# A change to a kernel

A Trainium2 kernel in Tile for eight cores. Each change is traced through the code before it is run; then its result is given, and at the end why.

## The inputs

From the reference program:

~~~python
kernel_name = 'mk_adaln_d1_jaxref_r4_48d38d'
~~~

The reference program's inputs, by name, type and shape, before any split over the cores:

~~~text
L0_attn_x: bfloat16 [4, 1024, 256]
L0_attn_w_qkv: bfloat16 [768, 256]
L0_attn_b_qkv: bfloat16 [768]
L0_attn_w_o: bfloat16 [256, 256]
L0_attn_b_o: bfloat16 [256]
L0_ffn_gate_weight: bfloat16 [32, 256]
L0_ffn_e_score_correction_bias: bfloat16 [32]
L0_ffn_experts_gate_up: bfloat16 [32, 256, 256]
L0_ffn_experts_down: bfloat16 [32, 256, 128]
L0_ffn_shared_gate_w: bfloat16 [256, 256]
L0_ffn_shared_up_w: bfloat16 [256, 256]
L0_ffn_shared_down_w: bfloat16 [256, 256]
L0_c: bfloat16 [4, 256]
L0_wmod: bfloat16 [256, 1536]
~~~

## The kernel

This version passes the check below.

~~~python
import concourse.tile as tile
from concourse import mybir, bass
AF = mybir.ActivationFunctionType
ALU = mybir.AluOpType
AX = mybir.AxisListType
BF = mybir.dt.bfloat16
F16 = mybir.dt.float16
F32 = mybir.dt.float32
F32R = mybir.dt.float32r
B8 = ("core_a", "core_b", "hbm")
def input_shard_spec():
    return {
        "L0_attn_x": (("core_a", "core_b"), None, None),
        "L0_attn_w_qkv": ("hbm", None),
        "L0_attn_b_qkv": ("hbm",),
        "L0_c": (("core_a", "core_b"), None),
    }
def kernel(tc, ins, outs):
    nc = tc.nc
    x_d = ins["L0_attn_x"]
    with (
        tc.sbuf_pool(name="cst", bufs=1) as cst,
        tc.sbuf_pool(name="wrk", bufs=2) as wrk,
        tc.psum_pool(name="psS", bufs=2) as psS,
        tc.psum_pool(name="psG", bufs=3) as psG,
        tc.psum_pool(name="psO", bufs=1) as psO,
        tc.tile_pool(name="drm", bufs=2, space=bass.MemoryType.DRAM) as drm,
    ):
        x_sb = cst.tile([128, 8, 256], BF, name="x_sb")
        xv = x_d[0].rearrange("(t p) d -> p t d", p=128)
        nc.scalar.dma_start(out=x_sb[:, 0:4, :], in_=xv[:, 0:4, :])
        nc.sync.dma_start(out=x_sb[:, 4:8, :], in_=xv[:, 4:8, :])
        c_col = cst.tile([128, 2], BF, name="c_col")
        nc.scalar.dma_start(out=c_col[:], in_=ins["L0_c"][0].rearrange("(k p) -> p k", p=128))
        wmod = cst.tile([128, 2, 1536], BF, name="wmod")
        wmv = ins["L0_wmod"][:].rearrange("(k p) n -> p k n", p=128)
        nc.sync.dma_start(out=wmod[:, :, 0:512], in_=wmv[:, :, 0:512])
        wqT = cst.tile([128, 2, 384], BF, name="wqT")
        nc.sync.dma_start_transpose(wqT[:], ins["L0_attn_w_qkv"][:])
        b_row = cst.tile([1, 384], BF, name="b_row")
        nc.gpsimd.dma_start(out=b_row[:], in_=ins["L0_attn_b_qkv"][:].rearrange("(o n) -> o n", o=1))
        nc.sync.dma_start(out=wmod[:, :, 512:1536], in_=wmv[:, :, 512:1536])
        bo_b = cst.tile([128, 256], BF, name="bo_b")
        nc.gpsimd.dma_start(out=bo_b[:], in_=ins["L0_attn_b_o"][:].rearrange("(o n) -> o n", o=1).broadcast_to([128, 256]))
        eb_b = cst.tile([128, 32], BF, name="eb_b")
        nc.gpsimd.dma_start(out=eb_b[:], in_=ins["L0_ffn_e_score_correction_bias"][:].rearrange("(o n) -> o n", o=1).broadcast_to([128, 32]))
        xo = cst.tile([128, 4, 256], BF, name="xo")
        pid = nc.gpsimd.partition_id()
        nc.gpsimd.dma_start(out=xo[:], in_=x_d[0, bass.ds((pid % 2) * 512, 512), :].rearrange("(k p) d -> p k d", p=128))
        woT = cst.tile([128, 2, 256], BF, name="woT")
        nc.sync.dma_start_transpose(woT[:], ins["L0_attn_w_o"][:])
        gtT = cst.tile([128, 2, 32], BF, name="gtT")
        nc.sync.dma_start_transpose(gtT[:], ins["L0_ffn_gate_weight"][:])
        guT = cst.tile([128, 2, 34 * 256], BF, name="guT")
        dnT = cst.tile([128, 34 * 256], BF, name="dnT")
        guf = ins["L0_ffn_experts_gate_up"][:].rearrange("e i h -> (e i) h")
        dnf = ins["L0_ffn_experts_down"][:].rearrange("e o i -> (e o) i")
        for e in range(2):
            nc.sync.dma_start_transpose(guT[:, :, (32 + e) * 256:(32 + e) * 256 + 128], ins["L0_ffn_shared_gate_w"][e * 128:(e + 1) * 128, :])
            nc.sync.dma_start_transpose(guT[:, :, (32 + e) * 256 + 128:(33 + e) * 256], ins["L0_ffn_shared_up_w"][e * 128:(e + 1) * 128, :])
        nc.sync.dma_start_transpose(dnT[:, 32 * 256:34 * 256].rearrange("p (a f) -> p a f", a=2), ins["L0_ffn_shared_down_w"][:])
        for q in range(4):
            nc.sync.dma_start_transpose(guT[:, :, q * 2048:(q + 1) * 2048], guf[q * 2048:(q + 1) * 2048, :])
            nc.sync.dma_start_transpose(dnT[:, q * 2048:(q + 1) * 2048].rearrange("p (a f) -> p a f", a=1), dnf[q * 2048:(q + 1) * 2048, :])
        nc.scalar.preload_act_table_set("natural_log_exp_and_others")
        idf = cst.tile([128, 128], F32, name="idf")
        nc.vector.memset(idf[:], 0.0)
        nc.gpsimd.affine_select(out=idf[:], in_=idf[:], pattern=[[-1, 128]], compare_op=ALU.not_equal, fill=1.0, base=0, channel_multiplier=1)
        wq = cst.tile([128, 2, 8, 32], F32R, name="wq")
        wk = cst.tile([128, 2, 8, 32], F32R, name="wk")
        wv = cst.tile([128, 2, 8, 16], F32R, name="wv")
        nc.gpsimd.memset(wk[:].bitcast(F32), 0.0)
        nc.gpsimd.memset(wq[:].bitcast(F32), 0.0)
        E = cst.tile([128, 128], BF, name="E")
        nc.vector.memset(E[:], 0.0)
        for i in range(4):
            nc.vector.memset(E[32 * i:32 * i + 16, 32 * i + 16:32 * i + 17], 1.0)
        ones = cst.tile([128, 128], BF, name="ones")
        nc.vector.memset(ones[:], 1.0)
        onesf = cst.tile([128, 1], F32, name="onesf")
        nc.vector.memset(onesf[:], 1.0)
        eps = cst.tile([128, 1], F32, name="eps")
        nc.vector.memset(eps[:], 1e-5)
        tiny = cst.tile([128, 1], F32, name="tiny")
        nc.vector.memset(tiny[:], 1e-19)
        mhalf = cst.tile([128, 1], F32, name="mhalf")
        nc.vector.memset(mhalf[:], -0.5)
        OY = psO.tile([128, 512], F32, name="OY")
        nc.vector.memset(OY[:], 0.0)
        Ov = OY[:, 0:136].rearrange("p (h r d) -> p h r d", h=2, r=4)
        Yv = OY[:, 256:512]
        br2 = cst.tile([1, 2, 8, 32], BF, name="br2")
        nc.gpsimd.memset(br2[:], 0.0)
        nc.gpsimd.memset(br2[:, 1, :, 16:17], -1.0)
        V = cst.tile([128, 8, 8, 17], F16, name="V")
        nc.gpsimd.memset(V[:, :, :, 16:17], 1.0)
        idb = cst.tile([128, 128], BF, name="idb")
        nc.gpsimd.tensor_copy(idb[:], idf[:])
        nidx = cst.tile([128, 32], F32, name="nidx")
        nc.gpsimd.iota(nidx[:], pattern=[[-1, 32]], base=0, channel_multiplier=0, allow_small_or_imprecise_dtypes=True)
        nc.gpsimd.tensor_scalar(nidx[:], nidx[:], 1e-30, 0.0, op0=ALU.mult, op1=ALU.add)
        ec = cst.tile([128, 2], F32, name="ec")
        nc.scalar.activation(ec[:], c_col[:], AF.Exp, scale=-1.0)
        nc.vector.tensor_scalar(ec[:], ec[:], 1.0, None, op0=ALU.add)
        nc.vector.reciprocal(ec[:], ec[:])
        nc.vector.tensor_tensor(ec[:], ec[:], c_col[:], op=ALU.mult)
        sc2 = cst.tile([128, 2, 2], BF, name="sc2")
        nc.vector.tensor_copy(sc2[:, :, 0], ec[:])
        nc.vector.tensor_tensor(sc2[:, :, 1], ec[:], sc2[:, :, 0], op=ALU.subtract)
        mcol = cst.tile([128, 8], F32, name="mcol")
        def mod_cols(g):
            pm = psG.tile([128, 512], F32, name="pm", tag="gu")
            for n in range(4):
                blk = 6 * g + n
                for k in range(2):
                    nc.tensor.matmul(pm[:, 2 * n:2 * n + 2], lhsT=wmod[:, k, blk * 128:(blk + 1) * 128], rhs=sc2[:, k, :], start=(k == 0), stop=(k == 1))
            mtmp = wrk.tile([128, 8], F32, name="mtmp")
            nc.vector.tensor_copy(mtmp[:], pm[:, :8])
            mt = mtmp[:].rearrange("p (n t) -> p n t", t=2)
            nc.vector.tensor_tensor(mcol[:, 4 * g:4 * g + 4], mt[:, :, 0], mt[:, :, 1], op=ALU.add)
            nc.vector.tensor_scalar(mcol[:, 4 * g + 2:4 * g + 4], mcol[:, 4 * g + 2:4 * g + 4], 1.0, None, op0=ALU.add)
        mod_cols(0)
        wqv = wqT[:].rearrange("p k (h c) -> p k h c", c=48)
        for k in range(2):
            nc.gpsimd.tensor_copy(wk[:, k, :, 0:16], wqv[:, k, :, 16:32])
        for k in range(2):
            nc.gpsimd.tensor_scalar(wq[:, k, :, 0:16], wqv[:, k, :, 0:16], 0.25, 0.0, op0=ALU.mult, op1=ALU.add)
        for k in range(2):
            nc.gpsimd.tensor_copy(wv[:, k, :, :], wqv[:, k, :, 32:48])
        brv = b_row[:].rearrange("o (h c) -> o h c", c=48)
        nc.gpsimd.tensor_scalar(br2[:, 0, :, 0:16], brv[:, :, 0:16], 0.25, 0.0, op0=ALU.mult, op1=ALU.add)
        nc.gpsimd.tensor_copy(br2[:, 1, :, 0:16], brv[:, :, 16:32])
        bv = cst.tile([1, 128], BF, name="bv")
        nc.gpsimd.tensor_copy(bv[:].rearrange("o (h c) -> o h c", c=16), brv[:, :, 32:48])
        pb = psG.tile([128, 512], F32, name="pb", tag="gu")
        for n in range(4):
            qk, qd = n // 2, n % 2
            nc.tensor.matmul(pb[:, n:n + 1], lhsT=br2[:, qk, qd * 4:qd * 4 + 4, :], rhs=ones[0:1, 0:1], start=True, stop=True)
        nc.tensor.matmul(pb[:, 4:5], lhsT=E[:], rhs=ones[:, 0:1], start=True, stop=True)
        bcol = cst.tile([128, 5], F32, name="bcol")
        nc.vector.tensor_copy(bcol[:], pb[:, :5])
        rmask = cst.tile([128, 1], F32, name="rmask")
        nc.vector.tensor_scalar(rmask[:], bcol[:, 4:5], 1.0 / 16, None, op0=ALU.mult)
        st = cst.tile([128, 8, 6], F32, name="st")
        mv = cst.tile([128, 8, 2], F32, name="mv")
        rstd = cst.tile([128, 8], F32, name="rstd")
        nmr = cst.tile([128, 8], F32, name="nmr")
        z = wrk.tile([128, 8, 256], F32, name="z", tag="big")
        E0 = wrk.tile([128, 4096], F32R, name="E0", tag="ev", bufs=1)
        hT = E0[:, 0:2048].rearrange("p (k n) -> p k n", k=2)
        early = [E0[:, 2048 + 512 * i:2560 + 512 * i].bitcast(F32) for i in range(4)]
        def ln_stats(hf):
            h4 = slice(4 * hf, 4 * hf + 4)
            for t in range(4 * hf, 4 * hf + 4):
                nc.vector.bn_stats(st[:, t, :], x_sb[:, t, :])
            for t in range(4 * hf, 4 * hf + 4):
                nc.vector.bn_aggr(mv[:, t, :], st[:, t, :])
            nc.scalar.activation(rstd[:, h4], mv[:, h4, 1], AF.Ln, bias=eps[:])
            nc.scalar.activation(rstd[:, h4], rstd[:, h4], AF.Exp, scale=-0.5)
            nc.vector.scalar_tensor_tensor(nmr[:, h4], in0=mv[:, h4, 0], scalar=-1.0, in1=rstd[:, h4], op0=ALU.mult, op1=ALU.mult)
        def ln_apply(hf):
            pz = psS.tile([128, 2, 512], F32, name="pz", tag="S")
            for i in range(4):
                t = 4 * hf + i
                if i % 2 == 0:
                    nc.scalar.activation(z[:, t, :], x_sb[:, t, :], AF.Identity, scale=rstd[:, t:t + 1], bias=nmr[:, t:t + 1])
                else:
                    nc.gpsimd.tensor_scalar(z[:, t, :], x_sb[:, t, :], rstd[:, t:t + 1], nmr[:, t:t + 1], op0=ALU.mult, op1=ALU.add)
                for k in range(2):
                    nc.tensor.transpose(pz[:, k, i * 128:(i + 1) * 128], z[:, t, k * 128:(k + 1) * 128], idf[:])
            sl = slice(hf * 512, hf * 512 + 512)
            nc.scalar.activation(hT[:, 0, sl], pz[:, 0, :], AF.Identity, scale=mcol[:, 2:3], bias=mcol[:, 0:1])
            nc.vector.tensor_scalar(hT[:, 1, sl], pz[:, 1, :], mcol[:, 3:4], mcol[:, 1:2], op0=ALU.mult, op1=ALU.add)
        ln_stats(0)
        ln_apply(0)
        ln_stats(1)
        ln_apply(1)
        KT = cst.tile([128, 2, 1024], F32R, name="KT")
        QT = cst.tile([128, 2, 1024], F32R, name="QT")
        hq = hT.rearrange("p k (s b a) -> p k a b s", b=2, a=8)
        def proj_k(qd, kmh, hf):
            sl = slice(hf * 512, hf * 512 + 512)
            pk = psG.tile([128, 512], F32, name="pk", tag="gu")
            for k in range(2):
                nc.tensor.matmul(pk[:], lhsT=wk[:, k, qd * 4:qd * 4 + 4, :], rhs=hT[:, k, sl], start=(k == 0), stop=(k == 1))
            if qd == 0:
                nc.scalar.activation(KT[:, qd, sl], pk[:], AF.Identity, bias=bcol[:, 2 + qd:3 + qd])
            else:
                nc.vector.tensor_scalar(KT[:, qd, sl], pk[:], bcol[:, 2 + qd:3 + qd], None, op0=ALU.add)
            nc.vector.tensor_reduce(kmh[:, 0, hf:hf + 1], KT[:, qd, sl], axis=AX.X, op=ALU.max)
            nc.vector.tensor_reduce(kmh[:, 1, hf:hf + 1], KT[:, qd, sl], axis=AX.X, op=ALU.min)
        def key_range(kmh):
            km = wrk.tile([128, 2], F32, name="km")
            nc.vector.tensor_tensor(km[:, 0:1], kmh[:, 0, 0:1], kmh[:, 0, 1:2], op=ALU.max)
            nc.vector.tensor_tensor(km[:, 1:2], kmh[:, 1, 0:1], kmh[:, 1, 1:2], op=ALU.min)
            nc.vector.tensor_tensor(km[:], km[:], km[:], op=ALU.mult)
            Ek = wrk.tile([128, 2, 128], BF, name="Ek")
            for i in range(2):
                nc.vector.tensor_scalar(Ek[:, i, :], E[:], km[:, i:i + 1], km[:, i:i + 1], op0=ALU.mult, op1=ALU.mult)
            return Ek
        def proj_q(qd, hf):
            pq = psG.tile([128, 512], F32, name="pq", tag="gu")
            for r2 in range(2):
                o = pq[:].rearrange("p (a b s) -> p a b s", a=4, b=2)[:, :, r2, :]
                for k in range(2):
                    nc.tensor.matmul(o, lhsT=wq[:, k, qd * 4:qd * 4 + 4, :], rhs=hq[:, k, hf * 4:hf * 4 + 4, r2, :], start=(k == 0), stop=(k == 1))
            q_sb = early[hf]
            nc.scalar.activation(q_sb, pq[:], AF.Identity, bias=bcol[:, qd:qd + 1])
            q2 = wrk.tile([128, 512], F32, name="q2", bufs=1)
            nc.scalar.activation(q2[:], q_sb, AF.Square)
            q4 = wrk.tile([128, 3, 512], BF, name="q4")
            if qd == 0:
                nc.scalar.activation(q4[:, 2, :], q2[:], AF.Square)
            else:
                nc.gpsimd.tensor_tensor(q4[:, 2, :], q2[:], q2[:], op=ALU.mult)
            nc.vector.scalar_tensor_tensor(q4[:, 0, :], in0=q_sb, scalar=0.0, in1=q4[:, 2, :], op0=ALU.is_gt, op1=ALU.mult)
            nc.gpsimd.tensor_tensor(q4[:, 1, :], q4[:, 2, :], q4[:, 0, :], op=ALU.subtract)
            return q_sb, q4
        def calc_c(qd, hf, q_sb, q4, Ek):
            pc = psG.tile([128, 512], F32, name="pc", tag="gu")
            for i in range(2):
                nc.tensor.matmul(pc[:], lhsT=Ek[:, i, :], rhs=q4[:, i, :], start=(i == 0), stop=(i == 1))
            c1 = early[2 + hf]
            nc.scalar.activation(c1, pc[:], AF.Ln, bias=tiny[:])
            nc.scalar.activation(c1, c1, AF.Exp, scale=0.25)
            nc.vector.scalar_tensor_tensor(QT[:, qd, hf * 512:hf * 512 + 512], in0=c1, scalar=rmask[:], in1=q_sb, op0=ALU.mult, op1=ALU.add)
        def proj_v(g):
            pv = psG.tile([128, 4, 128], F32, name="pv", tag="gu")
            for i in range(4):
                t = 4 * g + i
                for k in range(2):
                    nc.tensor.matmul(pv[:, i, :], lhsT=hT[:, k, t * 128:(t + 1) * 128], rhs=wv[:, k, :, :], start=(k == 0), stop=False)
                nc.tensor.matmul(pv[:, i, :], lhsT=ones[0:1, :], rhs=bv[:], start=False, stop=True)
            for i in range(4):
                nc.vector.tensor_copy(V[:, 4 * g + i, :, 0:16], pv[:, i, :].rearrange("p (h d) -> p h d", d=16))
        kmh0 = cst.tile([128, 2, 2], F32, name="kmh0")
        kmh1 = cst.tile([128, 2, 2], F32, name="kmh1")
        proj_k(0, kmh0, 0)
        proj_k(0, kmh0, 1)
        qh0 = proj_q(0, 0)
        Ek0 = key_range(kmh0)
        calc_c(0, 0, *qh0, Ek0)
        proj_v(0)
        proj_v(1)
        qh1 = proj_q(0, 1)
        calc_c(0, 1, *qh1, Ek0)
        KTs = cst.tile([128, 2, 1024], F32R, name="KTs")
        QTs = cst.tile([128, 2, 1024], F32R, name="QTs")
        def prep():
            mod_cols(1)
            yield
            gtr = cst.tile([128, 2, 32], F32R, name="gtr")
            nc.gpsimd.tensor_copy(gtr[:], gtT[:])
            scb = wrk.tile([128, 2, 2, 128], BF, name="scb", bufs=1)
            for k in range(2):
                for j in range(2):
                    nc.gpsimd.tensor_scalar(scb[:, k, j, :], ones[:], sc2[:, k, j:j + 1], 0.0, op0=ALU.mult, op1=ALU.add)
            yield
            gab = []
            for n, off in ((0, 512), (1, 1280)):
                pg = psG.tile([128, 512], F32, name="pg", tag="gu")
                for k in range(2):
                    for j in range(2):
                        nc.tensor.matmul(pg[:, :256], lhsT=scb[:, k, j, :], rhs=wmod[:, k, off:off + 256], start=(k + j == 0), stop=(k + j == 2))
                yield
                gr = wrk.tile([128, 256], F32, name="gr", bufs=1)
                nc.vector.tensor_copy(gr[:], pg[:, :256])
                sg = wrk.tile([128, 256], F32, name="sg", bufs=1)
                nc.gpsimd.tensor_scalar(sg[:], gr[:], 0.0, 2.0, op0=ALU.is_ge, op1=ALU.mult)
                ab = wrk.tile([128, 256], F32, name="ab", bufs=1)
                nc.gpsimd.tensor_scalar(ab[:], gr[:], -1.0, 0.25, op0=ALU.mult, op1=ALU.max)
                yield
                nc.vector.tensor_tensor(ab[:], ab[:], gr[:], op=ALU.max)
                gt = cst.tile([128, 256], F32, name=f"g{n}")
                nc.vector.scalar_tensor_tensor(gt[:], in0=sg[:], scalar=-1.0, in1=ab[:], op0=ALU.add, op1=ALU.mult)
                gab.append(gt)
                yield
            wo2 = cst.tile([128, 2, 256], F32R, name="wo2")
            for k in range(2):
                nc.gpsimd.tensor_tensor(wo2[:, k, :], woT[:, k, :], gab[0][:], op=ALU.mult)
            gabo = wrk.tile([128, 256], F32, name="gabo", bufs=1)
            nc.gpsimd.tensor_tensor(gabo[:], gab[0][:], bo_b[:], op=ALU.mult)
            for k in range(4):
                nc.gpsimd.tensor_tensor(xb[:, k, :], xo[:, k, :], gabo[:], op=ALU.add)
            sml.update(gtr=gtr, gb=gab[1], wo2=wo2)
        def prep_q1():
            for hf in range(2):
                sl = slice(hf * 512, hf * 512 + 512)
                pk = psG.tile([128, 512], F32, name="pk", tag="gu")
                for k in range(2):
                    nc.tensor.matmul(pk[:], lhsT=wk[:, k, 4:8, :], rhs=hT[:, k, sl], start=(k == 0), stop=(k == 1))
                yield
                nc.vector.tensor_scalar(KT[:, 1, sl], pk[:], bcol[:, 3:4], None, op0=ALU.add)
                yield
                nc.vector.tensor_reduce(kmh1[:, 0, hf:hf + 1], KT[:, 1, sl], axis=AX.X, op=ALU.max)
                nc.vector.tensor_reduce(kmh1[:, 1, hf:hf + 1], KT[:, 1, sl], axis=AX.X, op=ALU.min)
            qs = []
            for hf in range(2):
                pq = psG.tile([128, 512], F32, name="pq", tag="gu")
                for r2 in range(2):
                    o = pq[:].rearrange("p (a b s) -> p a b s", a=4, b=2)[:, :, r2, :]
                    for k in range(2):
                        nc.tensor.matmul(o, lhsT=wq[:, k, 4:8, :], rhs=hq[:, k, hf * 4:hf * 4 + 4, r2, :], start=(k == 0), stop=(k == 1))
                yield
                q_sb = early[hf]
                nc.vector.tensor_scalar(q_sb, pq[:], bcol[:, 1:2], None, op0=ALU.add)
                q2 = wrk.tile([128, 512], F32, name="q2", bufs=1)
                nc.gpsimd.tensor_tensor(q2[:], q_sb, q_sb, op=ALU.mult)
                q4 = wrk.tile([128, 3, 512], BF, name="q4")
                nc.gpsimd.tensor_tensor(q4[:, 2, :], q2[:], q2[:], op=ALU.mult)
                qs.append((q_sb, q4))
                yield
            Ek1 = key_range(kmh1)
            for q_sb, q4 in qs:
                yield
                nc.vector.scalar_tensor_tensor(q4[:, 0, :], in0=q_sb, scalar=0.0, in1=q4[:, 2, :], op0=ALU.is_gt, op1=ALU.mult)
                nc.gpsimd.tensor_tensor(q4[:, 1, :], q4[:, 2, :], q4[:, 0, :], op=ALU.subtract)
            yield
            c1s = []
            for hf, (q_sb, q4) in enumerate(qs):
                yield
                pc = psG.tile([128, 512], F32, name="pc", tag="gu")
                for i in range(2):
                    nc.tensor.matmul(pc[:], lhsT=Ek1[:, i, :], rhs=q4[:, i, :], start=(i == 0), stop=(i == 1))
                c1 = early[2 + hf]
                nc.scalar.activation(c1, pc[:], AF.Ln, bias=tiny[:])
                nc.scalar.activation(c1, c1, AF.Exp, scale=0.25)
                c1s.append(c1)
            for hf, (q_sb, q4) in enumerate(qs):
                yield
                nc.vector.scalar_tensor_tensor(QT[:, 1, hf * 512:hf * 512 + 512], in0=c1s[hf], scalar=rmask[:], in1=q_sb, op0=ALU.mult, op1=ALU.add)
            swap(1)
        def swap(qd):
            for T, Ts in ((KT, KTs), (QT, QTs)):
                for g in range(2):
                    nc.sync.dma_start(out=Ts[64 * g:64 * g + 64, qd, :].bitcast(F32), in_=T[64 - 64 * g:128 - 64 * g, qd, :].bitcast(F32))
        sml = {}
        xb = cst.tile([128, 4, 256], F32, name="xb")
        mine = cst.tile([128, 4, 256], BF, name="mine")
        den = cst.tile([128, 4, 2, 8], F32, name="den")
        x1s = cst.tile([128, 4, 256], F32, name="x1s")
        def out_proj(p, a):
            pa = psG.tile([128, 512], F32, name="pa", tag="gu")
            for h in range(2):
                nc.tensor.transpose(pa[:, h * 128:(h + 1) * 128], a[:, h].rearrange("p r d -> p (r d)"), idf[:])
            aT = wrk.tile([128, 2, 2, 64], F32R, name="aT")
            nc.vector.tensor_copy(aT[:].rearrange("p b h s -> p h b s"), pa[:, :256].rearrange("p (h b s) -> p h b s", h=2, b=2))
            po = psG.tile([128, 512], F32, name="po", tag="gu")
            for r2 in range(2):
                nc.tensor.matmul(po[:, :256], lhsT=aT[:, r2].rearrange("p h s -> p (h s)"), rhs=sml["wo2"][:, r2, :], start=(r2 == 0), stop=(r2 == 1))
            nc.vector.tensor_tensor(x1s[:, p, :], po[:, :256], xb[:, p, :], op=ALU.add)
        def S_emit(u):
            p, hf = u // 8, u // 4 % 2
            qd = p // 2
            S = [psS.tile([128, 1024], F32, name="S", tag="S") for _ in range(2)]
            Ps = []
            sl = slice(hf * 512, hf * 512 + 512)
            for g in range(2):
                t = 2 * (u % 4) + g
                for h in range(2):
                    if p == 0 or g == 0:
                        b, K, Q = 64 * (p % 2) + 32 * h, KT, QT
                    else:
                        b, K, Q = 64 * (1 - p % 2) + 32 * h, KTs, QTs
                    nc.tensor.matmul(S[g][:, h * 512:h * 512 + 512], lhsT=K[b:b + 32, qd, t * 128:(t + 1) * 128], rhs=Q[b:b + 32, qd, sl], start=True, stop=True)
            for g in range(2):
                P = wrk.tile([128, 2, 512], BF, name="P", bufs=4)
                nc.scalar.activation(P[:].rearrange("p a b -> p (a b)"), S[g][:], AF.Exp)
                Ps.append(P)
            return Ps
        def AV_emit(u, Ps):
            p = u // 8
            for g in range(2):
                t = 2 * (u % 4) + g
                for h in range(2):
                    for r in range(4):
                        nc.tensor.matmul(Ov[:, h, r, :], lhsT=Ps[g][:, h, r * 128:(r + 1) * 128], rhs=V[:, t, 2 * p + h, :],
                                         start=False, stop=(t == 7), skip_group_check=True)
        avals = {}
        def half_end(p, hf):
            if hf == 0:
                avals[p] = wrk.tile([128, 2, 8, 16], F32, name="a")
            a = avals[p]
            oc = wrk.tile([128, 2, 4, 17], F32, name="oc")
            nc.vector.tensor_copy(oc[:], Ov)
            nc.vector.memset(OY[:, 0:136], 0.0)
            nc.gpsimd.tensor_copy(den[:, p, hf, :].rearrange("p (h r) -> p h r", h=2), oc[:, :, :, 16])
            rec = wrk.tile([128, 2, 4], F32, name="rec")
            nc.vector.reciprocal(rec[:], oc[:, :, :, 16])
            for h in range(2):
                nc.vector.tensor_tensor(a[:, h, 4 * hf:4 * hf + 4, :], oc[:, h, :, 0:16],
                                        rec[:, h].rearrange("p (r o) -> p r o", o=1).broadcast_to([128, 4, 16]), op=ALU.mult)
        chunk = {}
        def chain(p):
            a = avals[p]
            yield "S"
            pa = psG.tile([128, 512], F32, name="pa", tag="gu")
            for h in range(2):
                nc.tensor.transpose(pa[:, h * 128:(h + 1) * 128], a[:, h].rearrange("p r d -> p (r d)"), idf[:])
            yield "W"
            aT = wrk.tile([128, 2, 2, 64], F32R, name="aT")
            nc.vector.tensor_copy(aT[:].rearrange("p b h s -> p h b s"), pa[:, :256].rearrange("p (h b s) -> p h b s", h=2, b=2))
            yield "S"
            x1 = x1s[:, p, :]
            po = psG.tile([128, 512], F32, name="po", tag="gu")
            for r2 in range(2):
                nc.tensor.matmul(po[:, :256], lhsT=aT[:, r2].rearrange("p h s -> p (h s)"), rhs=sml["wo2"][:, r2, :], start=(r2 == 0), stop=(r2 == 1))
            yield "W"
            nc.vector.tensor_tensor(x1, po[:, :256], xb[:, p, :], op=ALU.add)
            yield
            s6 = wrk.tile([128, 6], F32, name="s6")
            nc.vector.bn_stats(s6[:], x1)
            yield
            m2 = wrk.tile([128, 2], F32, name="m2")
            nc.vector.bn_aggr(m2[:], s6[:])
            yield
            ve = wrk.tile([128, 1], F32, name="ve")
            nc.vector.tensor_scalar(ve[:], m2[:, 1:2], 1e-5, None, op0=ALU.add)
            rs = wrk.tile([128, 1], F32, name="rs")
            nc.gpsimd.tensor_tensor(rs[:], ve[:], mhalf[:], op=ALU.pow)
            yield "W"
            z2 = wrk.tile([128, 256], F32, name="z2")
            nc.vector.tensor_scalar(z2[:], x1, m2[:, 0:1], rs[:], op0=ALU.subtract, op1=ALU.mult)
            yield "S"
            pz2 = psG.tile([128, 512], F32, name="pz2", tag="gu")
            h2r = wrk.tile([128, 2, 128], F32R, name="h2r")
            h2 = wrk.tile([128, 2, 128], BF, name="h2")
            for k in range(2):
                nc.tensor.transpose(pz2[:, k * 128:(k + 1) * 128], z2[:, k * 128:(k + 1) * 128], idf[:])
            yield "W"
            for k in range(2):
                nc.vector.tensor_scalar(h2r[:, k, :], pz2[:, k * 128:(k + 1) * 128], mcol[:, 6 + k:7 + k], mcol[:, 4 + k:5 + k], op0=ALU.mult, op1=ALU.add)
            nc.gpsimd.tensor_copy(h2[:], h2r[:])
            chunk[p] = dict(h2=h2)
            yield "S"
            pr = psG.tile([128, 512], F32, name="pr", tag="gu")
            for k in range(2):
                nc.tensor.matmul(pr[:, :32], lhsT=h2r[:, k, :], rhs=sml["gtr"][:, k, :], start=(k == 0), stop=(k == 1))
            sc = wrk.tile([128, 32], F32, name="sc")
            nc.scalar.activation(sc[:], pr[:, :32], AF.Exp, scale=-1.0)
            queue.extend((p, n) for n in range(17))
            yield "S"
            nc.vector.tensor_scalar(sc[:], sc[:], 1.0, None, op0=ALU.add)
            yield
            nc.vector.reciprocal(sc[:], sc[:])
            yield
            sf = wrk.tile([128, 32], F32, name="sf")
            nc.vector.tensor_tensor(sf[:], sc[:], eb_b[:], op=ALU.add)
            yield
            gs = wrk.tile([128, 8], F32, name="gs")
            nc.vector.tensor_reduce(gs[:], sf[:].rearrange("p (g e) -> p g e", e=4), axis=AX.X, op=ALU.max)
            yield
            m8 = wrk.tile([128, 8], F32, name="m8")
            nc.vector.max(m8[:], gs[:])
            yield
            gm = wrk.tile([128, 8], F32, name="gm")
            nc.vector.tensor_scalar(gm[:], gs[:], m8[:, 3:4], None, op0=ALU.is_ge)
            yield
            nc.vector.tensor_tensor(sf[:].rearrange("p (g e) -> p g e", e=4), sf[:].rearrange("p (g e) -> p g e", e=4),
                                    gm[:].rearrange("p (g o) -> p g o", o=1).broadcast_to([128, 8, 4]), op=ALU.mult)
            yield
            nc.vector.tensor_tensor(sf[:], sf[:], nidx[:], op=ALU.add)
            yield
            m8b = wrk.tile([128, 8], F32, name="m8b")
            nc.vector.max(m8b[:], sf[:])
            yield
            wsum = wrk.tile([128, 1], F32, name="wsum")
            w = wrk.tile([128, 32], F32, name="w")
            nc.vector.scalar_tensor_tensor(w[:], in0=sf[:], scalar=m8b[:, 5:6], in1=sc[:], op0=ALU.is_ge, op1=ALU.mult, accum_out=wsum[:])
            yield
            nc.vector.tensor_scalar(wsum[:], wsum[:], 1e-20, None, op0=ALU.add)
            yield
            nc.vector.reciprocal(wsum[:], wsum[:])
            yield
            cmb = wrk.tile([128, 32], BF, name="cmb")
            nc.vector.tensor_scalar(cmb[:], w[:], wsum[:], 1.25, op0=ALU.mult, op1=ALU.mult)
            yield "S"
            pt = psG.tile([128, 1024], BF, name="pt", tag="gu")
            nc.tensor.transpose(pt[:32, :128], cmb[:], idb[:])
            yield "W"
            cT = wrk.tile([32, 128], BF, name="cT")
            nc.vector.tensor_copy(cT[:], pt[:32, :128])
            cb = cbs[p % 2]
            if p < 3:
                cd = drm.tile([32, 128], BF, name="cd")
                nc.sync.dma_start(out=cd[:], in_=cT[:])
                for g in range(2):
                    nc.sync.dma_start(out=cb[:, 16 * g:16 * g + 16, :], in_=cd[16 * g:16 * g + 16, :].rearrange("(o e) t -> o e t", o=1).broadcast_to([128, 16, 128]))
                for _ in range(6):
                    yield "S"
            else:
                yield "S"
                for g in range(8):
                    if g % 2 == 0:
                        pcb = psS.tile([128, 2, 4, 128], F32, name="pcb", tag="S")
                    for e in range(4):
                        nc.tensor.matmul(pcb[:, g % 2, e, :], lhsT=idb[0:32, 4 * g + e:4 * g + e + 1].broadcast_to([32, 128]), rhs=cT[:], start=True, stop=True)
                    nc.scalar.activation(cb[:, 4 * g:4 * g + 4, :], pcb[:, g % 2], AF.Identity)
                    if g % 2 == 1:
                        yield "S"
            chunk[p].update(cb=cb, ready=True)
        cbs = [wrk.tile([128, 32, 128], BF, name=f"cb{i}", tag="big") for i in range(2)]
        queue = []
        half = []
        pend = []
        chains = []
        stuck = [None]
        def drip(n=1):
            for _ in range(n):
                if not chains or stuck[0] == "S":
                    return
                stuck[0] = next(chains[0], "E")
                if stuck[0] == "E":
                    chains.pop(0)
                    stuck[0] = None
        def hop():
            if stuck[0] == "S":
                stuck[0] = None
                drip()
        def pair(p, n):
            j = ([16] + list(range(16)))[n]
            h2 = chunk[p]["h2"]
            G = psG.tile([128, 2, 2, 128], F32, name="G", tag="gu")
            for gu in range(2):
                for e in range(2):
                    for k in range(2):
                        o = (2 * j + e) * 256 + gu * 128
                        nc.tensor.matmul(G[:, gu, e, :], lhsT=guT[:, k, o:o + 128], rhs=h2[:, k, :], start=(k == 0), stop=(k == 1))
            th = wrk.tile([128, 256], BF, name="th", bufs=3)
            g2 = G[:, 0].rearrange("p e t -> p (e t)")
            nc.scalar.activation(th[:], g2, AF.Tanh, scale=0.5)
            w1 = wrk.tile([128, 256], BF, name="w1", bufs=3)
            nc.vector.scalar_tensor_tensor(w1[:], in0=th[:], scalar=1.0, in1=g2, op0=ALU.add, op1=ALU.mult)
            half.append((p, n, j, G, w1))
        def second():
            p, n, j, G, w1 = half.pop(0)
            u2 = G[:, 1].rearrange("p e t -> p (e t)")
            w2 = wrk.tile([128, 256], BF, name="w2", bufs=12)
            nc.vector.tensor_tensor(w2[:], w1[:], u2, op=ALU.mult)
            hc = wrk.tile([128, 256], BF, name="hc", bufs=6)
            if j < 16:
                cb = cbs[p % 2]
                weigh.append(lambda: nc.gpsimd.tensor_tensor(hc[:], w2[:], cb[:, 2 * j:2 * j + 2, :].rearrange("p e t -> p (e t)"), op=ALU.mult))
            else:
                weigh.append(lambda: nc.gpsimd.tensor_scalar(hc[:], w2[:], 0.5, 0.0, op0=ALU.mult, op1=ALU.add))
            pend.append([p, n, j, hc, 0])
        weigh = []
        def weights():
            k = 0
            for q in pend:
                if q[4] == 0 and weigh and (q[1] == 0 or "cb" in chunk[q[0]]) and k < 2:
                    weigh.pop(0)()
                    q[4] = 1
                    k += 1
                elif q[4] == 0:
                    break
                else:
                    q[4] += 1
        def down():
            p, n, j, hc, _ = pend.pop(0)
            for e in range(2):
                nc.tensor.matmul(Yv, lhsT=hc[:, e * 128:(e + 1) * 128], rhs=dnT[:, (2 * j + e) * 256:(2 * j + e + 1) * 256], start=False, stop=(n == 16 and e == 1), skip_group_check=True)
            if n == 16:
                yg = wrk.tile([128, 256], F32, name="yg")
                nc.vector.tensor_tensor(yg[:], Yv, sml["gb"][:], op=ALU.mult)
                if p < 3:
                    nc.vector.memset(Yv, 0.0)
                nc.gpsimd.tensor_tensor(mine[:, p, :], yg[:], x1s[:, p, :], op=ALU.add)
        def downs(most):
            for _ in range(most):
                if pend and pend[0][4] >= 2:
                    down()
        def moe_step():
            if queue and len(pend) + len(half) < 11 and all("cb" in chunk[q] for q in {v[0] for v in pend + half} - {queue[0][0]}):
                pair(*queue.pop(0))
            if len(half) > 1 or (half and not queue):
                second()
            weights()
        pr0 = prep()
        pr1 = prep_q1()
        swap(0)
        with tc.manual_schedule(engines={mybir.EngineType.PE, mybir.EngineType.Activation, mybir.EngineType.DVE}):
            Ps = {0: S_emit(0)}
            for u in range(32):
                if u + 1 < 32:
                    Ps[u + 1] = S_emit(u + 1)
                if u < 8:
                    for _ in range(3):
                        next(pr1, None)
                drip(7)
                moe_step()
                moe_step()
                AV_emit(u, Ps.pop(u))
                downs(3)
                if u < 8:
                    next(pr0, None)
                    next(pr0, None)
                if u % 4 == 3:
                    half_end(u // 8, u // 4 % 2)
                if u % 8 == 7:
                    chains.append(chain(u // 8))
                hop()
            while chains or queue or half or pend:
                drip(7)
                moe_step()
                hop()
                drip(7)
                moe_step()
                downs(3)
                hop()
        every = wrk.tile([128, 4, 8, 256], BF, name="every", tag="ev", bufs=1)
        ov = outs[0][:].rearrange("b s d -> (b s) d").rearrange("(r k p) f -> p k r f", r=8, k=4)
        with tc.collective(replica_groups=[list(range(8))], shared_outs=[every[:]], sems=4) as cc:
            for k in range(4):
                cc.remote_dma_broadcast_einops(every[:, k], mine[:, k], remote_sem=cc.sems[k], repeat="R p f -> S p R f")
            for k in range(4):
                cc.wait_inc(cc.sems[k], 16, acquire=[every[:, k]])
        for k in range(4):
            nc.sync.dma_start(out=ov[:, k], in_=every[:, k])
~~~

## The check

Each version is built for the chip and then run in the instruction-level simulator with its race detector on. The run must end, and the outputs must be finite and agree with the reference within bounds. A version can fail by a data race, a semaphore race, a deadlock, NaN or inf, wrong values, a read of memory that it has not written, or a refusal by the build. The simulator fills memory that was never written with NaN and refuses most reads of bytes that still belong to an earlier tile. Tile gives a tile its slot at its first write; tiles of one tag take their slots in the order in which the code first writes them, while other ready work may be reordered; a deadlock over slots is found when the kernel is built.

## Change 1, to the kernel above

~~~diff
--- before.py
+++ after.py
@@ -422,6 +422,8 @@
             z2 = wrk.tile([128, 256], F32, name="z2")
             nc.vector.tensor_scalar(z2[:], x1, m2[:, 0:1], rs[:], op0=ALU.subtract, op1=ALU.mult)
             yield "S"
+            if p < 3:
+                yield "S"
             pz2 = psG.tile([128, 512], F32, name="pz2", tag="gu")
             h2r = wrk.tile([128, 2, 128], F32R, name="h2r")
             h2 = wrk.tile([128, 2, 128], BF, name="h2")
@@ -475,6 +477,8 @@
             cmb = wrk.tile([128, 32], BF, name="cmb")
             nc.vector.tensor_scalar(cmb[:], w[:], wsum[:], 1.25, op0=ALU.mult, op1=ALU.mult)
             yield "S"
+            if p < 3:
+                yield "S"
             pt = psG.tile([128, 1024], BF, name="pt", tag="gu")
             nc.tensor.transpose(pt[:32, :128], cmb[:], idb[:])
             yield "W"
@@ -568,7 +572,7 @@
                 nc.gpsimd.tensor_tensor(mine[:, p, :], yg[:], x1s[:, p, :], op=ALU.add)
         def downs(most):
             for _ in range(most):
-                if pend and pend[0][4] >= 2:
+                if pend and pend[0][4] >= 4:
                     down()
         def moe_step():
             if queue and len(pend) + len(half) < 11 and all("cb" in chunk[q] for q in {v[0] for v in pend + half} - {queue[0][0]}):
@@ -584,19 +588,18 @@
             for u in range(32):
                 if u + 1 < 32:
                     Ps[u + 1] = S_emit(u + 1)
-                if u < 8:
-                    for _ in range(3):
-                        next(pr1, None)
+                AV_emit(u, Ps.pop(u))
+                if u < 15:
+                    next(pr1, None)
                 drip(7)
+                if u % 4 == 3:
+                    half_end(u // 8, u // 4 % 2)
                 moe_step()
                 moe_step()
-                AV_emit(u, Ps.pop(u))
                 downs(3)
-                if u < 8:
+                if u < 7:
                     next(pr0, None)
                     next(pr0, None)
-                if u % 4 == 3:
-                    half_end(u // 8, u // 4 % 2)
                 if u % 8 == 7:
                     chains.append(chain(u // 8))
                 hop()
~~~

### Trace

1. The diff, in order.
 - `chain`: an added `if p < 3: yield "S"` before `pz2` (psG tag "gu") is written.
 - `chain`: the same addition before `pt` (also tag "gu").
 - `downs`: the age test goes from `>= 2` to `>= 4`; it delays when `hc` (6 slots) is read and when bank `OY` gets the down matmuls.
 - Main loop: `AV_emit` moves to just after `S_emit(u + 1)`.
 - Main loop: `pr1` goes from three `next` calls in each of u = 0..7 to one call in each of u = 0..14.
 - Main loop: `half_end` moves ahead of the two `moe_step` calls.
 - Main loop: `pr0` keeps two calls per trip, for u < 7 instead of u < 8.

2. The chain yields. `drip` returns while `stuck[0] == "S"`, and `hop` clears that state and advances one step. An extra "S" therefore costs one more `hop`. `z2` is written before the yield and read after it, in a `wrk` tag of two slots, with one chain running at a time from `chains[0]`. The order of first writes into "gu" within a chain does not change. The closing `while chains ...` loop calls `hop` twice per trip, so the chains still finish. This place only costs time.

3. The age test. Could an entry in `pend` never reach 4? `weights()` runs on every `moe_step`, sets `q[4] = 1` when the entry is weighed, and later does `q[4] += 1`. The while loop runs as long as `pend` is non-empty, so ages keep growing. Could `hc` starve? Two are weighed per step, so four steps can ask for eight `hc` tiles with six slots. The seventh gpsimd write then waits for the first `down`, which is a PE matmul reading its own `hc` and `dnT`. `w2` has 12 slots against at most 11 entries, by `len(pend) + len(half) < 11`. The printed lines show no cycle.

4. `AV_emit` and `half_end`. At u = 3, `AV_emit(3)` writes `Ov` for t = 6, 7. Then `half_end(0, 0)` copies `Ov` to `oc` and memsets `OY[:, 0:136]`. `AV_emit(4)` comes one trip later. The down matmuls write columns 256:512 of the same bank; two engines on one bank and quadrant must be kept apart, as the Trainium skill's page "PSUM — Partial Sum Buffer" states, and Tile's bank-level dependencies within the one tile `OY` serialize them. `chains.append` still follows `half_end(p, 1)` in the same trip, so `a` is complete in program order.

5. `pr0` by count. `prep` yields after `mod_cols(1)` (1), after `scb` (2), and three times in each of two passes (3 to 8). Call 9 runs `wo2`, `gabo`, `xb` and `sml.update`. Two calls per trip put call 9 at u = 4. Fourteen calls exceed nine. `sml` is first read by chain 0, from u = 8 on. Closed with room to spare.

6. `pr1` by count. Does `prep_q1` need more than the 15 calls it now gets?
 - First loop, hf = 0, 1: one yield after the `pk` matmuls and one after the `KT` write: yields 1 to 4.
 - Query loop, hf = 0, 1: one yield after the `pq` matmuls and one after `qs.append`: yields 5 to 8.
 - After `key_range(kmh1)`, the loop over `qs` yields at its top: 9, 10.
 - The bare `yield`: 11.
 - The `pc` loop yields at its top: 12, 13.
 - The last loop yields at its top: 14, 15, each ahead of its `QT[:, 1, hf * 512:...]` write.
 - After that loop comes `swap(1)`.

7. Calls against yields. Call k stops at yield k. Call 1 (u = 0) stops after the first `pk` matmuls. Call 8 (u = 7) stops after the second `qs.append`. Call 13 (u = 12) emits the first `pc`, its Ln and its Exp. Call 14 (u = 13) emits the second. Call 15 (u = 14) writes `QT[:, 1, 0:512]` and stops at yield 15, the top of the hf = 1 pass. The write of `QT[:, 1, 512:1024]` and `swap(1)` need call 16. The old loop made 24 calls, so its count reached the end.

8. Does any other line finish the generator? `pr1` appears only in `pr1 = prep_q1()` and in `next(pr1, None)` under `if u < 15`. The closing while loop does not advance it. The other writers of these buffers: `calc_c` writes `QT` with qd = 0 only, since both calls pass 0; `swap(0)` writes `KTs[:, 0, :]` and `QTs[:, 0, :]`. `KTs` and `QTs` get no memset. So `KTs[:, 1, :]`, `QTs[:, 1, :]` and `QT[:, 1, 512:1024]` have no writer.

9. The readers. In trip u = 15, `S_emit(16)` has p = 16 // 8 = 2, hf = 0, qd = 1. For g = 0 it takes `KT` and `QT[..., 1, 0:512]`, both written by then (calls 2, 4 and 15). For g = 1 the branch `p == 0 or g == 0` is false, so `K, Q = KTs, QTs` with b = 64 and 96, and the matmul reads `KTs[64:96, 1, 128:256]` and `QTs[64:96, 1, 0:512]`. No instruction writes those bytes. At u = 19, `S_emit(20)` with hf = 1 also reads the missing half of `QT`. All units 16 to 31 are touched.

10. Which symptom? The tiles have slots from their first writes, in `swap(0)` and `calc_c`, so the tiles exist and only their regions lack data. The bytes are in the bufs=1 `cst` pool, never written, and hold the NaN fill. The Exp and AV matmuls would carry NaN on into `mine`, but the read itself comes before any such result.

11. PSUM slots for the slower `pr1`. A `pk` or `pq` now stays held from one trip to the next (u = 0 to 1, 2 to 3, 4 to 5, 6 to 7), beside at most one `pg` held across a trip (call 6 to call 7 of `pr0`, u = 2 to 3). That is two of three "gu" slots, and no chain or pair runs before u = 8. Each held tile is read by the next DVE step without needing a later "gu" tile, so this does not block.

12. Weighing. The chain, aging, `AV_emit`, `half_end` and `pr0` changes close. The one certain fault, on every schedule, is that `prep_q1` stops one call short, so the swapped qd = 1 keys and queries and half of `QT` are read without ever having been written. The forecast is a read of unwritten memory, first at `S_emit(16)`; NaN in the output would be its consequence.

Verdict before the run: it reads memory that it has not written, or goes out of bounds (chance of passing: 3 in 100).

### Result

The version read memory that it had not written, or went out of bounds.

~~~text
concourse.bass_interp.WorkerFailure: Worker process crashed during simulation: 1 (exit code 1), 2 (exit code 1), 3 (exit code 1), 4 (exit code 1), 5 (exit code 1), 6 (exit code 1), 7 (exit code 1), 8 (exit code 1)
Worker 1 raised RuntimeError: Attempt to read data for sbuf tensor KTs_382 (id: 55) accessed memory that's uninitialized
(The other workers' errors are in this exception's `raised`, and on stderr.)
~~~

## Trying a fix

Steps 6 to 9 found this fault. `KTs_382` in worker 1's message is the tile `KTs`, whose qd = 1 half waits for call 16 of `pr1`; `if u < 15` gives 15. A call at u = 15 would follow `S_emit(16)`, so dropping the work-free yield 11 is preferred.

~~~diff
--- before.py
+++ after.py
@@ -316,5 +316,4 @@
                 nc.vector.scalar_tensor_tensor(q4[:, 0, :], in0=q_sb, scalar=0.0, in1=q4[:, 2, :], op0=ALU.is_gt, op1=ALU.mult)
                 nc.gpsimd.tensor_tensor(q4[:, 1, :], q4[:, 2, :], q4[:, 0, :], op=ALU.subtract)
-            yield
             c1s = []
             for hf, (q_sb, q4) in enumerate(qs):
~~~

With 14 yields, call 15 at u = 14 writes `QT[:, 1, 512:1024]` and runs `swap(1)`, ahead of `S_emit(16)` in trip 15. The two `pc` tiles move to u = 11 and 12, beside at most one held chain tile, so three "gu" slots suffice. Chain 0 ends at u = 22 and chain 1 transposes `a` at u = 23, before `half_end(3, 0)` needs that slot at u = 27. A second hidden fault in the aging remains the main risk. Chance of passing: 88 in 100.

The patched version was refused by the build.

~~~text
[INTERNAL_ERROR] [NCC_INLA001] Unhandled exception with message: === BIR verification failed ===
Reason: Instruction output is consumed by FP32r matmult I-294 but is not rounded to FP32r
Instruction: I-310
Opcode: Activation
Instruction Source: (Activation: I-310)Source Kernel "test_kernel:timed_kernel"File "kernel.py",line 208
~~~

### A second try, on top of the first

A build refusal now shows. It names an Activation, I-310, at line 208: `nc.scalar.activation(q_sb, pq[:], AF.Identity, bias=...)`. Its output is `early[hf]`, an unrounded `F32` bitcast inside `E0`, an `F32R` tile whose first 2048 columns are `hT`, the operand of FP32r matmuls such as, likely, I-294. The columns are disjoint, so likely the verifier judges by the whole tile, though the starting kernel passes with these lines. `early` needs its own `F32` tile. Its 8 KiB fit tag "big": `z` takes one slot and `early` the other, while `cb0` and `cb1` are first written after the last use of `early` at u = 14.

~~~diff
--- before.py
+++ after.py
@@ -147,7 +147,8 @@
         nmr = cst.tile([128, 8], F32, name="nmr")
         z = wrk.tile([128, 8, 256], F32, name="z", tag="big")
-        E0 = wrk.tile([128, 4096], F32R, name="E0", tag="ev", bufs=1)
+        E0 = wrk.tile([128, 2048], F32R, name="E0", tag="ev", bufs=1)
+        E1 = wrk.tile([128, 2048], F32, name="E1", tag="big")
         hT = E0[:, 0:2048].rearrange("p (k n) -> p k n", k=2)
-        early = [E0[:, 2048 + 512 * i:2560 + 512 * i].bitcast(F32) for i in range(4)]
+        early = [E1[:, 512 * i:512 * i + 512] for i in range(4)]
         def ln_stats(hf):
             h4 = slice(4 * hf, 4 * hf + 4)
~~~

No F32 write then lands in the tile that the FP32r projections read. No space is added: "ev" keeps the size of `every`, and "big" keeps two 8 KiB slots. `cb0` comes at u = 17, after `z` is finished, and `cb1` in chain 1, after `early`. The risk is that the verifier's complaint rests on something else, since the starting kernel had the same views, or that the aging hides a later fault. Chance of passing: 66 in 100.

The patched version passed the check.

The pass bears out that `prep_q1` now finishes with one call per trip; the patched version was not run on a chip. The change's pacing stays whole; only the pause before the `pc` groups is given up, and `if u < 16` would come too late. With `early` in its own `F32` tile the build accepts the kernel, but the whole-tile reading of the verifier remains unproven. The first hunk adds no wait. The second puts `early` into a slot of tag "big", so a `cb` tile that takes that slot is first written only after the last use of `early`.

## Why change 1 failed

Two rules decide the case. The first is the check's refusal of reads of never-written bytes, met by the code's yield count against its call count. The original kernel was protected by `for _ in range(3)` under `if u < 8`: 24 calls, with call 16 at u = 5.

The second, reported only for the first patched version, is the build's rule that an Activation's output which an FP32r matmul consumes must be written rounded to FP32r. `hT` is: both its writes in `ln_apply` go to an `F32R` view. The `F32` results in `early` shared its tile without sharing its columns, and no printed matmul reads `early`. The original kernel passed with that layout, so the layout alone does not explain the refusal. Separating the tiles removed the objection; that patch leaves the computed values as they were and only meets the verifier.

A chip would be harmed by the first fault, from the code alone: scores for units 16 to 31 would use leftover bytes as keys and queries (not run). For the second, the code shows no wrong operand.

The trace in hindsight. The forecast was right for the failing version's result, and by the real cause. Steps 6 and 7 decided it, and step 9 named the tile; its slice follows from the code, as the message gives none. The passing patched version keeps the extra chain yields, the age test of 4, the moved `AV_emit` and `half_end`, and the `pr0` count, so its pass supports steps 2 to 5 in the simulator. It also keeps one `pr1` call per trip, which supports step 11's slot count at that pace. Step 12 called the missing call the one certain fault; the build's refusal of the mixed `F32R` and `F32` tile was a second obstacle, which the trace did not foresee.

To carry over. When a change alters how often a generator that emits instructions is advanced, count its yields and require one call more than that, the last one placed before the first reader of what its tail writes. Where the build names an unrounded write into a tile that FP32r matmuls read, though the columns are disjoint, giving the float32 scratch its own tile can remove the refusal.
